# A change to a kernel

A Trainium2 kernel in raw Bass. Each change is traced through the code before it is run; then its result is given, and at the end why.

## The inputs

From the reference program:

~~~python
kernel_name = 'mk_metaformer_d1_conv_nchw1024_r4_504821'
~~~

The reference program's inputs, by name, type and shape:

~~~text
x: float32 [8, 256, 16, 16]
L0_conv_w1: float32 [8, 8]
L0_conv_b1: float32 [8]
L0_conv_gn_gamma: float32 [8]
L0_conv_gn_beta: float32 [8]
L0_conv_w_dw: float32 [8, 1, 3, 3]
L0_conv_b_dw: float32 [8]
L0_conv_w_pw: float32 [8, 8]
L0_conv_b_pw: float32 [8]
L0_conv_w_fp: float32 [8, 8]
L0_conv_b_fp: float32 [8]
L0_ffn_Wg: float32 [256, 8]
L0_ffn_W1: float32 [8, 256, 1024]
L0_ffn_b1: float32 [8, 1024]
L0_ffn_W2: float32 [8, 1024, 256]
L0_ffn_b2: float32 [8, 256]
~~~

## The kernel

This version passes the check below. Parts that the changes do not touch are left out, as marked.

~~~python
from contextlib import ExitStack
import numpy as np
import concourse.bass as bass
from concourse import mybir
ALU = mybir.AluOpType
ACT = mybir.ActivationFunctionType
AX_X = mybir.AxisListType.X
F32 = mybir.dt.float32
F16 = mybir.dt.float16
I32 = mybir.dt.int32
U32 = mybir.dt.uint32
U8 = mybir.dt.uint8
P = 128
B, C, H, W = 8, 256, 16, 16
PX = H * W
NTOK = B * PX
NBLK = NTOK // P
CG = 8
# ... lines 19 to 24 left out
TAPS = 3
E, F, TOP_K = 8, 1024, 2
DC, FC = C // P, F // P
SLOTS_MOST = NTOK * TOP_K
TILES = SLOTS_MOST // P + E - 1
TCOL = TILES + 1
TROWS = NTOK + P
EPS_C, EPS_G = 1e-6, 1e-5
XS, WS, HS, GS = 64.0, 256.0, 16.0, 16384.0
LOW = -3e38
PIECE = DC * F
EXPERT = 4 * PIECE
EARLY = 4
FIRST = SLOTS_MOST // P // E
QUARTERS = 4
NQ = E * QUARTERS
QF = F * DC // 2
NSTG = 4
QUARTERS_FIRST = QUARTERS
QUARTERS_AHEAD = QUARTERS + 1
# ... lines 45 to 51 stand in the diff
TINY = 1e-30
def _columns(widths):
    at, out = 0, {}
    for name, n in widths:
        out[name] = slice(at, at + n)
        at += n
    return out, at
CONST, NCONST = _columns([("ident", P), ("blocks", P), ("resize", H), ("own", CG),
                          ("tiles", TCOL), ("before", E * E), ("steps", NBLK), ("token", NBLK), ("rev", E),
                          ("spare", 1), ("minusrow", 1), ("spread", P), ("dft", DC * NMIX)])
C16, NC16 = _columns([("ident", P), ("earlier", P), ("ones", P), ("bias", P), ("iota", P), ("tiles", TCOL)])
PAR, NPAR = _columns([("w1", CG), ("wpw", CG), ("wdw", 9), ("b1", 1), ("gamma", 1), ("beta", 1),
                      ("bdw", 1), ("bpw", 1), ("bfp", 1), ("betarow", CG), ("wfp", CG * CG),
                      ("bpwrow", P), ("wg", HALVES * E), ("b1e", E * FC)])
def build(nc, x_tok, const, const16, params, w1, w2, b2, out):
    with ExitStack() as ctx:
        def sb(name, shape, dt=F32):
# ... lines 69 to 75 stand in the diff
        stg = late[:, 2 * (E - EARLY) * PIECE:].rearrange("p (s n) -> p s n", n=QF)
        xln_tok = late[:, 0:NBLK * C].rearrange("p (k c) -> p k c", c=C)
        o = NBLK * C
        xln_pad = late[:, o:o + NT * PAD * PAD].rearrange("p (t h w) -> p t h w", h=PAD, w=PAD)
        o += NT * PAD * PAD
        gated = late[:, o:o + NT * PX].rearrange("p (t n) -> p t n", n=PX)
# ... lines 82 to 88 stand in the diff
        xt = sb("xt", [P, NBLK, C])
        fb = sb("fb", [P, 6144])
        cst = sb("cst", [P, NCONST])
        c16 = sb("c16", [P, NC16], F16)
        par = sb("par", [P, NPAR])
        b2t = sb("b2t", [P, NBIAS, C])
        b1t = sb("b1t", [P, NBIAS, FC])
        perm = sb("perm", [P, E], U32)
        def view(at, n, dt=F32):
            v = fb[:, at:at + n]
            return v if dt is F32 else v.bitcast(dt)
        tapw = view(1024, TAPS * 96).rearrange("p (k m) -> p k m", m=96)
        coefw = view(1312, 4 * P).rearrange("p (t m) -> p t m", m=P)
        shifted = [view(at, 512) for at in (1824, 2336, 0, 512)]
        rf = view(2848, 2 * 512).rearrange("p (s n) -> p s n", s=2)
        xc = rf
        sq = view(3872, 2 * 2 * NF).rearrange("p (s n) -> p s n", s=2)
# ... lines 106 to 120 stand in the diff
        hlo = view(4608, F, F16).rearrange("p (s n) -> p s n", s=2)
        yb = view(5632, 2 * C).rearrange("p (s n) -> p s n", s=2)
        bn6 = sb("bn6", [P, NBLK, 6])
        mv = sb("mv", [P, NBLK, 2])
# ... lines 125 to 129 left out
        eps_c, eps_g = eps[:, 0:1], eps[:, 1:2]
        ones_row = sb("ones_row", [1, NT])
        w1d = view(5472, P)
        wpwd = sb("wpwd", [P, P])
        wfpd = view(5600, P)
# ... lines 135 to 142 left out
        r3 = view(5728, NT * 3).rearrange("p (t a) -> p t a", a=3)
        q3 = view(5776, NT * 6).rearrange("p (t a b) -> p t a b", a=3, b=2)
        s9 = late[:, o:o + NT * 9].rearrange("p (t a b) -> p t a b", a=3, b=3)
        dwm = sb("dwm", [P, NT])
        s2r = sb("s2r", [NT, 4, P])
        s2s = sb("s2s", [NT, 2, 16])
        s2c = sb("s2c", [P, NT])
        coef = sb("coef", [P, NT])
        bterm = sb("bterm", [P, NT])
# ... lines 152 to 159 stand in the diff
        sel16 = sb("sel16", [P, NBLK, E], F16)
# ... lines 161 to 172 stand in the diff
        gates = sb("gates", [P, TCOL])
# ... lines 174 to 180 stand in the diff
            return ps[:, 5 + s, :]
        const_in = sem("const_in")
        x_in = [sem(f"x_in{i}") for i in range(4)]
        stg_in = [sem(f"stg_in{i}") for i in range(NSTG)]
        bias_in = [sem(f"bias_in{i}") for i in range(NBIAS)]
        perm_done = sem("perm_done")
        spare_set = sem("spare_set")
        t_out = sem("t_out")
        xn_out = sem("xn_out")
        hi_done = sem("hi_done")
        x_logit_mm = sem("x_logit_mm")
        lo_done = sem("lo_done")
        dve_step = sem("dve_step")
        pad_zero = sem("pad_zero")
        ln_done = sem("ln_done")
        eps_set = sem("eps_set")
        var_c = sem("var_c")
        dev_c = sem("dev_c")
# ... lines 199 to 205 stand in the diff
        dft_done = sem("dft_done")
        sq_done = sem("sq_done")
        mag_done = sem("mag_done")
        root_done = sem("root_done")
# ... lines 210 to 224 left out
        map_done = sem("map_done")
        sig_done = sem("sig_done")
        z_done = sem("z_done")
        zt_done = sem("zt_done")
# ... lines 229 to 237 stand in the diff
        sel_done = sem("sel_done")
        prefix_mm = sem("prefix_mm")
        pay_done = sem("pay_done")
        hot_done = sem("hot_done")
        table_mm = sem("table_mm")
        table_done = sem("table_done")
        spare_zero = sem("spare_zero")
        g_in = [sem(f"g_in{i}") for i in range(UNROLL)]
        add_out = sem("add_out")
        xT_mm = sem("xT_mm")
        xT_done = sem("xT_done")
        l1_mm = sem("l1_mm")
# ... lines 250 to 255 left out
        def quarter(h, part):
            at, q = h // QUARTERS * EXPERT, h % QUARTERS
            if q < DC:
# ... lines 259 to 266 left out
        def staged(h):
            piece = stg[:, h % NSTG, :]
            return piece if h % QUARTERS < DC else piece.rearrange("p (f d) -> p f d", d=C)
        w1_dram = w1.rearrange("e (c p) f -> e p c f", p=P)
        w2_dram = w2.rearrange("e (c p) d -> e p c d", p=P)
        out_rows = out[0:NTOK, :].rearrange("(k p) c -> p k c", p=P)
        xn_dram = xn_rows[0:NTOK, :].rearrange("(k p) c -> p k c", p=P)
        x_dram = x_tok.rearrange("(k p) c -> p k c", p=P)
        col = lambda name, k=0: par[:, PAR[name].start + k:PAR[name].start + k + 1]
        cc = lambda name: cst[:, CONST[name]]
# ... lines 277 to 279 left out
        def _(sp):
            sp.dma_start(x_t := xt[:, 0:4, :], x_dram[:, 0:4, :]).then_inc(x_in[0], 16)
            sp.dma_start(par[:, :], params).then_inc(const_in, 16)
            sp.dma_start(cst[:, :], const).then_inc(const_in, 16)
            sp.dma_start(c16[:, :], const16).then_inc(const_in, 16)
            for q in range(1, 4):
# ... lines 286 to 292 stand in the diff
                    sp.reg_load(expert, perm[0:1, h // QUARTERS:h // QUARTERS + 1].bitcast(I32))
                e = sp.snap(expert, min_val=0, max_val=E - 1)
                if h >= NSTG:
                    sp.wait_ge(lo_done, h - NSTG + 1)
                q = h % QUARTERS
                if q < DC:
                    src = w1_dram[bass.ds(e, 1), :, q, :].rearrange("e p f -> (e p) f")
                else:
                    n = FC // 2
                    src = w2_dram[bass.ds(e, 1), :, (q - DC) * n:(q - DC + 1) * n, :].rearrange("e p c d -> (e p) c d")
                sp.dma_start(staged(h), src).then_inc(stg_in[h % NSTG], 16)
            tile_place, tile_expert = sp.alloc_register("tile_place"), sp.alloc_register("tile_expert")
            def biases(i):
                sp.reg_load(tile_place, texp[0:1, i:i + 1])
                at = sp.snap(tile_place, min_val=0, max_val=E - 1)
                sp.reg_load(tile_expert, perm[0:1, bass.ds(at, 1)].bitcast(I32))
                e = sp.snap(tile_expert, min_val=0, max_val=E - 1)
                if i >= NBIAS:
                    sp.wait_ge(y_done, i - NBIAS + 1)
                sp.dma_start(b1t[:, i % NBIAS, :], params[:, bass.ds(e * FC + PAR["b1e"].start, FC)])\
                    .then_inc(bias_in[i % NBIAS], 16)
# ... lines 314 to 332 stand in the diff
            for h in range(NSTG, quarters_at(0)[-1] + NSTG + 1):
                load(h)
            for n in range(1, TILES):
                if n + NBIAS - 1 < TILES:
                    biases(n + NBIAS - 1)
                for h in quarters_at(n):
                    if h + NSTG < NQ:
                        load(h + NSTG)
            sp.wait_ge(add_out, 16 * TILES)
        @block.gpsimd
# ... lines 343 to 363 stand in the diff
                    pool.wait_ge(padded, POOL_PADS)
                    pool.wait_ge(tr_copied, B)
                g.tensor_tensor(
                    out=gated[:, t].rearrange("p (h w) -> p h w", w=W), in0=xln_pad[:, t, 1:1 + H, 1:1 + W],
                    in1=sg[:, t, 0:H].unsqueeze(2).broadcast_to([P, H, W]), op=ALU.mult).then_inc(gate_row, 1)
            for t in range(DVE_GATES, NT):
                pool.wait_ge(gate_row, t + 1)
                gv = gated[:, t].rearrange("p (h w) -> p h w", w=W)
                g.tensor_tensor(out=gv, in0=gv, in1=sg[:, t, H:H + W].unsqueeze(1).broadcast_to([P, H, W]),
                                op=ALU.mult).then_inc(gate_col, 1)
            for u in range(NT // 2):
# ... lines 375 to 377 left out
                    pool.wait_ge(map_done, u - 1)
                for s in range(2):
                    t = 2 * u + s
                    g.tensor_tensor(
# ... lines 382 to 389 stand in the diff
            pool.wait_ge(xn_out, 16 * B)
            def gather(i):
                g = i % UNROLL
                if i >= UNROLL:
                    pool.wait_ge(xT_mm, i - (UNROLL - 1))
                nc.gpsimd.indirect_dma_start(
                    out=xg[:, g, :], out_offset=None, in_=xn_rows,
                    in_offset=bass.IndirectOffsetOnAxis(ap=idx[:, i:i + 1].bitcast(U32), axis=0),
                ).then_inc(g_in[g], 16)
            def add(i):
# ... lines 400 to 402 left out
                nc.gpsimd.indirect_dma_start(
                    out=out, out_offset=bass.IndirectOffsetOnAxis(ap=idx[:, i:i + 1].bitcast(U32), axis=0),
                    in_=yb[:, i % 2, :], in_offset=None, compute_op=ALU.add).then_inc(add_out, 16)
            for i in range(LEAD):
                gather(i)
            for i in range(TILES + LEAD):
# ... lines 409 to 413 left out
        def _(act):
            def split_hi(h):
                act.wait_ge(stg_in[h % NSTG], 16 * (h // NSTG + 1))
                nc.scalar.activation(quarter(h, 0), staged(h), ACT.Copy, scale=WS).then_inc(hi_done, 1)
            def deviation(dst, var, eps, done):
                nc.scalar.activation(dst, var, ACT.Sqrt, bias=eps[:, 0:1]).then_inc(done, 1)
# ... lines 420 to 425 left out
            for b in range(B):
# ... lines 427 to 435 left out
                nc.scalar.activation(xc[:, b % 2, :], ps[:, b % 2, :], ACT.Copy).then_inc(tr_copied, 1)
# ... lines 437 to 455 left out
            for g in range(2):
                n = NT // 2
                nc.scalar.activation(sg[:, g * n:(g + 1) * n, :],
                                     ps[:, 4, g * 256:(g + 1) * 256].rearrange("p (t n) -> p t n", t=n),
                                     ACT.Sigmoid, bias=col("b1"), scale=1.0 / H).then_inc(gate_sig, 1)
# ... lines 461 to 469 left out
            deviation(grs[:, :], gmv[:, :, 1], eps_g, dev_g)
            def sigmoids(u):
                act.wait_ge(map_done, u + 1)
                for t in (2 * u, 2 * u + 1):
                    if t == 0:
                        act.wait_ge(coef_done, 5)
                    if t >= 2:
# ... lines 477 to 513 stand in the diff
                if n >= 2:
                    act.wait_ge(h_done, n - 1)
                for f in range(FC):
                    a = nc.scalar.activation(hid[:, s, f * P:(f + 1) * P], h_ps(s)[:, f * P:(f + 1) * P],
                                             ACT.Gelu_apprx_tanh, bias=b1t[:, n % NBIAS, f:f + 1],
                                             scale=1.0 / (XS * WS))
                a.then_inc(gelu_done, 1)
        @block.tensor
        def _(pe):
            ident = cc("ident")
            dft = cc("dft").rearrange("p (c n) -> p c n", c=DC)
# ... lines 525 to 567 left out
            pe.wait_ge(tr_copied, B)
# ... lines 569 to 597 left out
            pe.transpose(ps[:, 5, 256:256 + NT], s2r[:, 2, :], ident[0:NT, 0:NT]).then_inc(small_mm, 1)
            taps(4)
            pe.wait_ge(small_ready, 5)
            pe.matmul(ps[:, 5, 288:288 + NT], cc("blocks"), bterm[:, :], start=True, stop=True).then_inc(small_mm, 1)
            taps(5)
            def back(b):
# ... lines 604 to 618 left out
                if b == B - 1:
# ... lines 620 to 626 left out
            for b in range(B - 2, B):
                back(b)
            pe.wait_ge(sel_done, 1)
            ones16, before16 = c16[:, C16["ones"]], c16[:, C16["earlier"]]
            selv = sel16[:, :, :].rearrange("p k e -> p (k e)")
            pre = ps[:, 5, 0:(NBLK + 1) * E].rearrange("p (k e) -> p k e", e=E)
            pe.matmul(pre[:, 0:NBLK, :], before16, sel16[:, :, :], start=True, stop=False, skip_group_check=True)
            for k in range(NBLK):
                n = NBLK - k
                m = pe.matmul(pre[:, k + 1:NBLK + 1, :], ones16,
# ... lines 637 to 657 stand in the diff
                pe.reg_load(expert[n % UNROLL], texp[0:1, n:n + 1])
            def piece(e, at, n):
                return wbytes[:, bass.ds(e * (2 * EXPERT) + 2 * at, 2 * n)].bitcast(F16)
            def step(n):
# ... lines 662 to 667 stand in the diff
                if two:
                    e2 = pe.snap(expert[(n - 2) % UNROLL], min_val=0, max_val=E - 1)
                if n < 2:
                    pe.wait_ge(xT_done, n + 1)
                else:
                    pe.wait_ge(h_done, n - 1)
                for f in range(FC):
                    for c in range(DC if one else 0):
                        pe.lower_ap(piece(e1, c * F + f * P + P - 1, 1))
                        pe.lower_ap(piece(e1, PIECE + c * F + f * P + P - 1, 1))
                    if two:
                        pe.lower_ap(piece(e2, 2 * PIECE + f * 2 * C, 2 * C))
                    for c in range(DC if one else 0):
# ... lines 681 to 683 left out
                        pe.matmul(dst, hi, xT[:, s, c * P:(c + 1) * P], start=(c == 0 and f % 4 == 0), stop=False,
                                  skip_group_check=True)
                        pe.matmul(dst, hi, xT[:, s, (2 + c) * P:(3 + c) * P], start=False, stop=False,
                                  skip_group_check=True)
                        m = pe.matmul(dst, lo, xT[:, s, c * P:(c + 1) * P], start=False, stop=(c == DC - 1),
                                      skip_group_check=True)
                        if (f, c) == (FC - 1, DC - 1):
                            m.then_inc(l1_mm, 1)
                    if two:
                        w = piece(e2, 2 * PIECE + f * 2 * C, 2 * C)
                        hi = piece(e2, 2 * PIECE + f * 2 * C, C)
                        pe.matmul(y_ps(s), hhi[:, s, f * P:(f + 1) * P], w, start=(f == 0), stop=False)
                        m = pe.matmul(y_ps(s)[:, 0:C], hlo[:, s, f * P:(f + 1) * P], hi, start=False,
# ... lines 697 to 699 left out
                    if f == 1 and n + 1 < TILES:
                        turn(n + 1)
                    if f == FC // 2 and n + 1 < TILES:
# ... lines 703 to 710 stand in the diff
            v = nc.vector
            steps = [0]
            def link(ins):
                steps[0] += 1
                ins.then_inc(dve_step, 1)
                dve.wait_ge(dve_step, steps[0])
            def split_lo(h):
                dve.wait_ge(hi_done, h + 1)
                v.scalar_tensor_tensor(out=quarter(h, 1), in0=staged(h), scalar=WS, in1=quarter(h, 0),
                                       op0=ALU.mult, op1=ALU.subtract).then_inc(lo_done, 1)
            def diag(dst, row):
                return v.tensor_tensor(out=dst.rearrange("p (g c) -> p g c", c=CG),
                                       in0=cc("blocks").rearrange("p (g c) -> p g c", c=CG),
                                       in1=row.unsqueeze(1).broadcast_to([P, P // CG, CG]), op=ALU.mult)
            v.memset(eps_c, EPS_C)
            v.memset(eps_g, EPS_G).then_inc(eps_set, 1)
            v.memset(ones_row[:, :], 1.0)
            v.memset(w1d[:, :], 1.0 / C).then_inc(small_ready, 1)
            def stats_c(b):
                if b % 2 == 0:
                    dve.wait_ge(x_in[b // 2], 16)
                for k in (2 * b, 2 * b + 1):
                    ins = v.bn_stats(bn6[:, k, :], xt[:, k, :])
                link(ins)
                for k in (2 * b, 2 * b + 1):
                    ins = v.bn_aggr(mv[:, k, :], bn6[:, k, :])
                ins.then_inc(var_c, 1)
            def norm_c(b):
                dve.wait_ge(dev_c, b + 1)
                link(v.reciprocal(rstd[:, 2 * b:2 * b + 2], dev[:, 2 * b:2 * b + 2]))
                for k in (2 * b, 2 * b + 1):
                    ins = v.tensor_scalar(xln_tok[:, k, :], xt[:, k, :], mv[:, k, 0:1], rstd[:, k:k + 1],
                                          ALU.subtract, ALU.mult)
                ins.then_inc(ln_done, 1)
            def power(t):
                dve.wait_ge(sq_done, t + 1)
                if t == 0:
                    dve.wait_ge(spare_set, 32)
                v.scalar_tensor_tensor(out=mag[:, t, :], in0=sq[:, t % 2, 0:NF], scalar=TINY, in1=sq[:, t % 2, NF:2 * NF],
                                       op0=ALU.max, op1=ALU.add).then_inc(mag_done, 1)
# ... lines 751 to 759 left out
            v.tensor_scalar(prow[:, CG:2 * CG], par[:, PAR["betarow"]], m1, None, ALU.subtract).then_inc(exp_in, 1)
# ... lines 761 to 765 left out
            link(v.tensor_tensor(out=prow[:, 4 * CG:5 * CG], in0=s1row, in1=cc("own"), op=ALU.mult))
            vcol, s1col = pcol[:, 3:4], pcol[:, 4:5]
            v.tensor_reduce(out=vcol, in_=prow[:, 3 * CG:4 * CG], axis=AX_X, op=ALU.add)
            link(v.tensor_reduce(out=s1col, in_=prow[:, 4 * CG:5 * CG], axis=AX_X, op=ALU.add))
            v.tensor_scalar(pcol[:, 5:14], par[:, PAR["wdw"]], vcol, None, ALU.mult)
            link(v.tensor_scalar(pcol[:, 14:15], vcol, col("bdw"), None, ALU.mult))
            v.scalar_tensor_tensor(out=pcol[:, 15:16], in0=s1col, scalar=col("bpw"), in1=pcol[:, 14:15],
                                   op0=ALU.mult, op1=ALU.add)
# ... lines 774 to 776 left out
            group = cc("blocks")[:, 0:P:CG]
            for k in range(TAPS * TAPS):
                ins = v.tensor_scalar(tapw[:, k % TAPS, k // TAPS * 32:k // TAPS * 32 + P // CG], group,
                                      pcol[:, 5 + k:6 + k], None, ALU.mult)
            ins.then_inc(tapw_done, 1)
            dve.wait_ge(small_mm, 1)
            for a in range(HALVES):
                v.tensor_tensor(out=wgc[:, a, :], in0=par[:, PAR["wg"].start + a * E:PAR["wg"].start + (a + 1) * E],
# ... lines 785 to 793 stand in the diff
            for b in range(2, B):
                if b + 1 < B:
                    stats_c(b + 1)
# ... lines 797 to 799 left out
            for b in (B - 2, B - 1):
# ... lines 801 to 803 left out
            v.tensor_tensor(out=xlg[:, :, :], in0=ps[:, 7, 0:NBLK * E].rearrange("p (k e) -> p k e", e=E),
                            in1=dev[:, :].unsqueeze(2).broadcast_to([P, NBLK, E]), op=ALU.mult)
            dve.wait_ge(padded, POOL_PADS)
            dve.wait_ge(tr_copied, B)
            link(v.tensor_reduce(out=tot[:, :], in_=rc[:, :, 0:H], axis=AX_X, op=ALU.add))
            v.tensor_copy(r3[:, :, 1:2], tot[:, :].unsqueeze(2))
            v.tensor_tensor(out=r3[:, :, 0:1], in0=tot[:, :].unsqueeze(2), in1=rc[:, :, H - 1:H], op=ALU.subtract)
            v.tensor_tensor(out=r3[:, :, 2:3], in0=tot[:, :].unsqueeze(2), in1=rc[:, :, 0:1], op=ALU.subtract)
            for n, c in ((0, W - 1), (1, 0)):
                v.tensor_copy(q3[:, :, 1, n:n + 1], rc[:, :, H + c:H + c + 1])
                for d, r in ((0, H - 1), (2, 0)):
                    ins = v.tensor_tensor(out=q3[:, :, d, n:n + 1], in0=rc[:, :, H + c:H + c + 1],
# ... lines 816 to 824 left out
            v.tensor_scalar(dwm[:, :], dwm[:, :], 1.0 / PX, col("bdw"), ALU.mult, ALU.add).then_inc(small_ready, 1)
# ... lines 826 to 835 left out
            v.tensor_tensor(out=row(0), in0=logits, in1=wide(0), op=ALU.subtract).then_inc(exp_in, 1)
# ... lines 837 to 852 left out
            for t in range(NT):
                ins = v.bn_aggr(gmv[:, t, :], gbn6[:, t, :])
            ins.then_inc(var_g, 1)
# ... lines 856 to 864 left out
            v.tensor_scalar(bterm[:, :], bterm[:, :], pcol[:, 15:16], None, ALU.add).then_inc(small_ready, 1)
            def weigh(t):
                if t >= 4:
                    dve.wait_ge(map_done, t // 2 - 1)
                v.tensor_scalar(coefw[:, t % 4, :], cc("blocks"), coef[:, t:t + 1], None, ALU.mult).then_inc(coef_done, 1)
# ... lines 870 to 873 left out
            v.tensor_reduce(out=fm[:, :, :], in_=mag.rearrange("p t (i j) -> p t i j", j=KW), axis=AX_X,
                            op=ALU.add).then_inc(fm_done, 1)
            dve.wait_ge(small_mm, 4)
            v.tensor_scalar(bias[:, :], ps[:, 5, 288:288 + NT], col("bfp"), None, ALU.add).then_inc(coef_done, 1)
# ... lines 878 to 881 left out
            def add_x(b):
                dve.wait_ge(zt_done, b + 1)
                v.tensor_tensor(out=xt[:, 2 * b:2 * b + 2, :], in0=ps[:, 2 + b % 2, :].rearrange("p (k c) -> p k c", c=C),
                                in1=xt[:, 2 * b:2 * b + 2, :], op=ALU.add).then_inc(t_done, 1)
            def stats_t(b):
                dve.wait_ge(t_done, b + 1)
                for k in (2 * b, 2 * b + 1):
                    ins = v.bn_stats(bn6[:, k, :], xt[:, k, :])
                link(ins)
# ... lines 891 to 903 stand in the diff
                    apply_gate(2 * b + 1)
                if b + 2 < B:
                    weigh(2 * b + 4)
                    weigh(2 * b + 5)
                if 2 <= b <= B:
# ... lines 909 to 911 left out
            link(v.tensor_tensor(out=lg[:, :, :], in0=ps[:, 4, 0:NBLK * E].rearrange("p (k e) -> p k e", e=E),
                                 in1=xlg[:, :, :], op=ALU.add))
            spread = lambda x: x.unsqueeze(2).broadcast_to([P, NBLK, E])
            rev = cc("rev").unsqueeze(1).broadcast_to([P, NBLK, E])
            source = lg
            for a in range(TOP_K):
                link(v.tensor_reduce(out=best[:, 0, :], in_=source[:, :, :], axis=AX_X, op=ALU.max))
                link(v.tensor_tensor(out=eq, in0=source[:, :, :], in1=spread(best[:, 0, :]), op=ALU.is_equal))
                link(v.tensor_tensor(out=eq, in0=eq, in1=rev, op=ALU.mult))
                link(v.tensor_reduce(out=best[:, 1, :], in_=eq, axis=AX_X, op=ALU.max))
                link(v.tensor_tensor(out=pick[:, a], in0=rev, in1=spread(best[:, 1, :]), op=ALU.is_equal))
                if a == 0:
                    source = rest
                    v.scalar_tensor_tensor(out=rest[:, :, :], in0=pick[:, 0], scalar=LOW, in1=lg[:, :, :],
                                           op0=ALU.mult, op1=ALU.add).then_inc(logit_done, 1)
                    dve.wait_ge(logit_done, 1)
# ... lines 928 to 934 stand in the diff
                                 in1=cc("steps").unsqueeze(1).broadcast_to([P, E, NBLK]), op=ALU.is_gt))
            link(v.tensor_reduce(out=tcnt[:, 0, :], in_=over, axis=AX_X, op=ALU.add))
            link(v.scalar_tensor_tensor(out=key, in0=tcnt[:, 0, :], scalar=float(E), in1=cc("rev"),
                                        op0=ALU.mult, op1=ALU.add))
            ahead = bn6[:, :, :].rearrange("p k a -> p (k a)")[:, 0:E * E].rearrange("p (e j) -> p e j", j=E)
            link(v.tensor_tensor(out=ahead, in0=key.unsqueeze(1).broadcast_to([P, E, E]),
                                 in1=key.unsqueeze(2).broadcast_to([P, E, E]), op=ALU.is_gt))
            low = view(2176 + E * NBLK, E * E).rearrange("p (e j) -> p e j", j=E)
            v.max(out=key_top, in_=key).then_inc(dve_step, 1)
            steps[0] += 1
            link(v.scalar_tensor_tensor(out=low, in0=ahead, scalar=float(P),
                                        in1=tcnt[:, 0, :].unsqueeze(1).broadcast_to([P, E, E]), op0=ALU.mult, op1=ALU.mult))
            v.max_index(out=perm[:, :], in_max=key_top, in_values=key).then_inc(perm_done, 1)
# ... lines 948 to 987 stand in the diff
            link(v.tensor_scalar(place16[:, 2], psum_pick[:, 1], GS, None, ALU.mult))
# ... lines 989 to 1002 stand in the diff
                if n >= 2:
                    dve.wait_ge(l2_mm, n - 1)
                v.tensor_scalar(hhi[:, s, :], hid[:, s, :], HS, None, ALU.mult).then_inc(hhi_done, 1)
                dve.wait_ge(hhi_done, n + 1)
                v.scalar_tensor_tensor(out=hlo[:, s, :], in0=hid[:, s, :], scalar=HS, in1=hhi[:, s, :],
                                       op0=ALU.mult, op1=ALU.subtract).then_inc(h_done, 1)
            def scaled(n):
# ... lines 1010 to 1013 left out
                    dve.wait_ge(add_out, 16 * n - 16)
                v.scalar_tensor_tensor(out=yb[:, s, :], in0=b2t[:, n % NBIAS, :], scalar=WS * HS, in1=y_ps(s)[:, C:2 * C],
                                       op0=ALU.mult, op1=ALU.add).then_inc(ylo_done, 1)
# ... lines 1017 to 1033 stand in the diff
                    scaled(n - 2)
def _constants():
    p = np.arange(P)
    c = np.zeros((P, NCONST), np.float32)
    c[:, CONST["ident"]] = np.eye(P)
# ... lines 1039 to 1042 left out
    np.add.at(resize, (lo, np.arange(H)), 1 - (pos - lo))
    np.add.at(resize, (np.minimum(lo + 1, CG - 1), np.arange(H)), pos - lo)
    c[:, CONST["resize"]] = resize[p % CG] / KW
    c[:, CONST["own"]] = p[:, None] % CG == np.arange(CG)
    c[:, CONST["tiles"]] = np.arange(TCOL)
    c[:, CONST["before"]] = (np.arange(E)[None, :] < np.arange(E)[:, None]).ravel()
    c[:, CONST["steps"]] = P * np.arange(NBLK)
    c[:, CONST["token"]] = P * np.arange(NBLK)[None, :] + p[:, None] - NTOK
    c[:, CONST["rev"]] = E - np.arange(E)
    c[:, CONST["minusrow"]] = -p[:, None]
    c[:, CONST["spare"]] = NTOK + p[:, None]
# ... lines 1054 to 1069 left out
    h[:, C16["tiles"]] = np.arange(TCOL)
# ... lines 1071 to 1104 left out
~~~

## The check

Each version is built for the chip and then run in the instruction-level simulator with its race detector on. The run must end, and the outputs must be finite and agree with the reference within bounds. A version can fail by a data race, a semaphore race, a deadlock, NaN or inf, wrong values, a read of memory that it has not written, or a refusal by the build. The simulator fills memory that was never written with NaN and refuses most reads of bytes that still belong to an earlier tile. The race detector takes semaphore waits and drains, with what follows from them, as order. Queue order serves between TensorE's matmuls and transposes, except in the row-tile case below; on another engine it does not order a compute instruction's write after an earlier compute instruction's read, whatever the distance. It also counts as data races, when nothing orders them, two engines on one PSUM bank and 32-partition quadrant, reads included; two matmuls from different row tiles of one tiling mode into one bank and quadrant; and two Pool instructions in which different Q7 cores both read or both write the same 16 partitions, the cores being counted from each operand's start partition. A wait on an engine's compute instruction covers its earlier compute instructions. Most reads of SBUF or PSUM bytes last written under another tensor's name are refused, padding included.

## Change 1, to the kernel above

~~~diff
--- before.py
+++ after.py
@@ -45,7 +45,7 @@
 UNROLL = 4
 LEAD = 3
 NBIAS = 4
-LATE_ROWS = B - 2
+SCALES_BEHIND = 5
 MULTIPLES = 1.5 * P * 2 ** 23
 DVE_GATES = 12
 POOL_PADS = 6
@@ -69,7 +69,7 @@
             return ctx.enter_context(nc.sbuf_tensor(name, shape, dt))
         def sem(name):
             return ctx.enter_context(nc.semaphore(name))
-        xn_rows = nc.dram_tensor("xn_rows", [TROWS, 2 * C], F16, kind="Internal").ap()
+        xn_rows = nc.dram_tensor("xn_rows", [TROWS, C], F32, kind="Internal").ap()
         wbytes = sb("wt", [P, 2 * (E * EXPERT + NSTG * 2 * QF)], U8)
         wt = wbytes[:, :].bitcast(F16)
         late = wt[:, EARLY * EXPERT:].bitcast(F32)
@@ -82,7 +82,7 @@
         z = gated
         o += NT * PX
         mag = late[:, o:o + NT * NF].rearrange("p (t n) -> p t n", n=NF)
-        zrow = late[:, o:o + C].bitcast(F16)
+        zrow = late[:, o:o + C]
         o += NT * NF
         sg = late[:, o:o + NT * (H + W)].rearrange("p (t n) -> p t n", n=H + W)
         o += NT * (H + W)
@@ -106,15 +106,12 @@
         sig = view(4448, 2 * PX).rearrange("p (s n) -> p s n", s=2)
         def place(n, at, size):
             return wt[:, n * EXPERT + at:n * EXPERT + at + size]
-        hot = place(1, 0, 2 * NBLK * P).rearrange("p (a r k) -> p a r k", a=TOP_K, k=NBLK)
-        by_row = place(1, 2 * NBLK * P, NBLK * P).rearrange("p (r k) -> p r k", k=NBLK)
-        by_tile = place(1, 3 * NBLK * P, 2 * NBLK * TCOL).rearrange("p (i q) -> p i q", q=2 * NBLK)
+        hot = place(1, 0, 2 * NBLK * P).rearrange("p (q r) -> p q r", r=P)
         xn = place(2, 0, EXPERT).bitcast(F32).rearrange("p (k n) -> p k n", n=C)
-        xrow = place(3, 0, EXPERT).rearrange("p (k n) -> p k n", n=2 * C)
         eq = view(1152, NBLK * E).rearrange("p (k e) -> p k e", e=E)
         rest = view(1280, NBLK * E).rearrange("p (k e) -> p k e", e=E)
-        pay = view(2400, 2 * NBLK * 4 * TCOL // 2, F16).rearrange("p (v i q) -> p v i q", v=4, i=TCOL)
-        xg = view(0, UNROLL * C, F16).rearrange("p (s n) -> p s n", s=UNROLL)
+        pay = late[:, 0:2560].bitcast(F16).rearrange("p (q v i) -> p q v i", v=4, i=TCOL)
+        xg = view(0, UNROLL * C).rearrange("p (s n) -> p s n", s=UNROLL)
         xT = view(1024, 512, F16).rearrange("p (s n) -> p s n", s=2)
         hid = view(1536, 2 * F).rearrange("p (s n) -> p s n", s=2)
         hhi = view(3584, F, F16).rearrange("p (s n) -> p s n", s=2)
@@ -152,8 +149,8 @@
         bias = sb("bias", [P, NT])
         fm = sb("fm", [P, NT, H])
         tmv = sb("tmv", [P, NBLK, 2])
-        trs = sb("trs", [P, NBLK])
         trs64 = sb("trs64", [P, NBLK])
+        minus_half = sb("minus_half", [P, NBLK])
         lg = sb("lg", [P, NBLK, E])
         best = sb("best", [P, 2, NBLK])
         sgl = sb("sgl", [P, NBLK, E])
@@ -161,12 +158,12 @@
         cnt = sb("cnt", [P, E])
         tcnt = sb("tcnt", [P, 3, E])
         slot = sb("slot", [P, NBLK, E])
-        pick = view(1664, 2 * NBLK * E).rearrange("p (a k e) -> p a k e", a=2, k=NBLK)
+        pick, picked = [late[:, at:at + 2 * NBLK * E].rearrange("p (a k e) -> p a k e", a=2, k=NBLK) for at in (2880, 3136)]
         psum_pick = sb("picked", [P, 2, 2, NBLK])
         shift64 = sb("shift64", [P, NBLK])
         place16 = sb("place16", [P, 4, 2, NBLK], F16)
-        tok16 = sb("tok16", [P, 2, NBLK], F16)
-        texpf = view(1920, TCOL * E).rearrange("p (i e) -> p i e", e=E)
+        tok16 = sb("tok16", [P, NBLK], F16)
+        texpf = late[:, 2560:2560 + TCOL * E].rearrange("p (i e) -> p i e", e=E)
         texpc = sb("texpc", [P, TCOL])
         texp = sb("texp", [P, TCOL], I32)
         idx = sb("idx", [P, TCOL], I32)
@@ -174,7 +171,7 @@
         found = sb("found", [P, TCOL])
         ps = ctx.enter_context(nc.psum_tensor("ps", [P, 8, 512], F32))
         QB, WB = [6, 7], [0, 1]
-        xT_ps = ps[:, 0, 0:256].bitcast(F16)
+        xT_ps = ps[:, 0, 0:256]
         def h_ps(s):
             return ps[:, 1 + 2 * s:3 + 2 * s, :].rearrange("p b n -> p (b n)")
         def y_ps(s):
@@ -199,7 +196,6 @@
         var_g = sem("var_g")
         dev_g = sem("dev_g")
         var_t = sem("var_t")
-        dev_t = sem("dev_t")
         tr_done = sem("tr_done")
         tr_copied = sem("tr_copied")
         padded = sem("padded")
@@ -229,9 +225,8 @@
         t_done = sem("t_done")
         xn_done = sem("xn_done")
         trs_done = sem("trs_done")
-        tables_set = sem("tables_set")
-        xhi_done = sem("xhi_done")
-        xlo_done = sem("xlo_done")
+        pool_step = sem("pool_step")
+        xThi_done = sem("xThi_done")
         logit_mm = sem("logit_mm")
         logit_done = sem("logit_done")
         sigl_done = sem("sigl_done")
@@ -286,7 +281,7 @@
                 sp.dma_start(xt[:, 4 * q:4 * q + 4, :], x_dram[:, 4 * q:4 * q + 4, :]).then_inc(x_in[q], 16)
             sp.wait_ge(spare_zero, 1)
             sp.dma_start(xn_rows[NTOK:TROWS, :], zrow).then_inc(spare_set, 16)
-            sp.dma_start(out[NTOK:TROWS, :], zrow.bitcast(F32)).then_inc(spare_set, 16)
+            sp.dma_start(out[NTOK:TROWS, :], zrow).then_inc(spare_set, 16)
             place, expert = sp.alloc_register("place"), sp.alloc_register("expert")
             def load(h):
                 if h % QUARTERS == 0:
@@ -314,19 +309,18 @@
                 sp.dma_start(b2t[:, i % NBIAS, :], b2[0:1, bass.ds(e * C, C)].broadcast_to([P, C]))\
                     .then_inc(bias_in[i % NBIAS], 16)
             def rows_out(b):
-                sp.wait_ge(xhi_done, 2 * b + 2)
-                sp.wait_ge(xlo_done, 2 * b + 2)
-                sp.dma_start(xn_dram[:, 2 * b:2 * b + 2, :], xrow[:, 2 * b:2 * b + 2, :]).then_inc(xn_out, 16)
+                sp.wait_ge(xn_done, 2 * b + 2)
+                sp.dma_start(xn_dram[:, 2 * b:2 * b + 2, :], xn[:, 2 * b:2 * b + 2, :]).then_inc(xn_out, 16)
             for b in range(B):
                 sp.wait_ge(t_done, b + 1)
                 sp.dma_start(out_rows[:, 2 * b:2 * b + 2, :], xt[:, 2 * b:2 * b + 2, :]).then_inc(t_out, 16)
-            for b in range(B - NSTG + 1):
-                rows_out(b)
+                if b == B - 2:
+                    for early in range(B - 1):
+                        rows_out(early)
             sp.wait_ge(perm_done, 1)
             for h in range(NSTG):
                 load(h)
-                if h + 1 < NSTG:
-                    rows_out(B - NSTG + 1 + h)
+            rows_out(B - 1)
             sp.wait_ge(table_done, 2)
             for i in range(NBIAS):
                 biases(i)
@@ -343,21 +337,25 @@
         def _(pool):
             nc.gpsimd.memset(late[:, NBLK * C:NBLK * C + NT * PAD * PAD], 0.0).then_inc(pad_zero, 1)
             nc.gpsimd.memset(zrow, 0.0).then_inc(spare_zero, 1)
+            nc.gpsimd.memset(minus_half[:, :], -0.5)
             nc.gpsimd.memset(fb[:, 1824:2848], 0.0)
             nc.gpsimd.memset(fb[:, 0:1024], 0.0).then_inc(pad_zero, 1)
             g = nc.gpsimd
             pool.wait_ge(pad_zero, 2)
-            def rows_lo(b):
-                for k in (2 * b, 2 * b + 1):
-                    pool.wait_ge(xhi_done, k + 1)
-                    g.tensor_tensor(out=xrow[:, k, C:2 * C], in0=xn[:, k, :], in1=xrow[:, k, 0:C],
-                                    op=ALU.subtract).then_inc(xlo_done, 1)
+            def scales(b):
+                at = slice(2 * b, 2 * b + 2)
+                pool.wait_ge(var_t, b + 1)
+                g.tensor_scalar(shift64[:, at], tmv[:, at, 0], -1.0, None, ALU.mult)
+                g.tensor_scalar(trs64[:, at], tmv[:, at, 1], EPS_G, 1.0 / XS ** 2, ALU.add, ALU.mult).then_inc(pool_step, 1)
+                pool.wait_ge(pool_step, 2 * b + 1)
+                g.tensor_tensor(out=trs64[:, at], in0=trs64[:, at], in1=minus_half[:, at], op=ALU.pow)\
+                    .then_inc(pool_step, 1)
+                pool.wait_ge(pool_step, 2 * b + 2)
+                g.tensor_tensor(out=shift64[:, at], in0=shift64[:, at], in1=trs64[:, at], op=ALU.mult).then_inc(trs_done, 1)
             for b in range(POOL_PADS):
                 pool.wait_ge(tr_copied, b + 1)
                 g.tensor_copy(inner(2 * b, 2), xc[:, b % 2, :].rearrange("p (t h w) -> p t h w", t=2, w=W))\
                     .then_inc(padded, 1)
-            g.tensor_scalar(by_row, c16[:, C16["iota"]].unsqueeze(2).broadcast_to([P, P, NBLK]), -1.0, 0.0,
-                            ALU.mult, ALU.add).then_inc(tables_set, 1)
             for t in range(NT):
                 pool.wait_ge(gate_sig, t // CG + 1)
                 if t == 0:
@@ -382,8 +380,10 @@
                         out=rf[:, u % 2, s * PX:(s + 1) * PX].rearrange("p (i j) -> p i j", j=W),
                         in0=cc("resize").unsqueeze(2).broadcast_to([P, H, W]),
                         in1=fm[:, t, :].unsqueeze(1).broadcast_to([P, H, W]), op=ALU.mult).then_inc(rf_done, 1)
-            for b in range(B):
-                rows_lo(b)
+                if u >= SCALES_BEHIND:
+                    scales(u - SCALES_BEHIND)
+            for b in range(B - SCALES_BEHIND, B):
+                scales(b)
             pool.wait_ge(table_done, 1)
             pool.wait_ge(spare_set, 32)
             pool.wait_ge(t_out, 16 * B)
@@ -477,37 +477,37 @@
                         act.wait_ge(z_done, t - 1)
                     nc.scalar.activation(sig[:, t % 2, :], ps[:, WB[u % 2], (t % 2) * PX:(t % 2 + 1) * PX],
                                          ACT.Sigmoid, bias=bias[:, t:t + 1]).then_inc(sig_done, 1)
-            def rows_hi(b):
-                act.wait_ge(trs_done, 1 if b < LATE_ROWS else 2)
+            def rows(b):
+                act.wait_ge(trs_done, b + 1)
                 for k in (2 * b, 2 * b + 1):
                     nc.scalar.activation(xn[:, k, :], xt[:, k, :], ACT.Identity, bias=shift64[:, k:k + 1],
                                          scale=trs64[:, k:k + 1]).then_inc(xn_done, 1)
-                for k in (2 * b, 2 * b + 1):
-                    act.wait_ge(xn_done, k + 1)
-                    nc.scalar.activation(xrow[:, k, 0:C], xn[:, k, :], ACT.Copy).then_inc(xhi_done, 1)
-            def deviations(b, n):
-                act.wait_ge(var_t, b + n)
-                deviation(trs[:, 2 * b:2 * (b + n)], tmv[:, 2 * b:2 * (b + n), 1], eps_g, dev_t)
+            def turned_hi(n):
+                act.wait_ge(xT_mm, n + 1)
+                if n >= 2:
+                    act.wait_ge(l1_mm, n - 1)
+                nc.scalar.activation(xT[:, n % 2, 0:C], xT_ps, ACT.Copy).then_inc(xThi_done, 1)
             for u in range(B):
                 sigmoids(u)
                 if u in (0, 1, 4, 5):
                     shift(u + 4 if u < 2 else u + 2)
-            deviations(0, LATE_ROWS)
-            for b in range(LATE_ROWS - 1):
-                rows_hi(b)
-            deviations(LATE_ROWS, B - LATE_ROWS)
-            for b in range(LATE_ROWS - 1, B):
-                rows_hi(b)
-            act.wait_ge(logit_done, 2)
-            nc.scalar.activation(sgl[:, :, :], lg[:, :, :], ACT.Sigmoid).then_inc(sigl_done, 1)
+                if u > SCALES_BEHIND:
+                    rows(u - SCALES_BEHIND - 1)
+            for b in range(B - SCALES_BEHIND - 1, B):
+                rows(b)
             for h in range(QUARTERS_FIRST):
                 split_hi(h)
+            act.wait_ge(logit_done, 2)
+            nc.scalar.activation(sgl[:, :, :], lg[:, :, :], ACT.Sigmoid, scale=1.0 / XS).then_inc(sigl_done, 1)
             nc.scalar.activation(scrap[:, :], eps_c, ACT.Gelu_apprx_tanh)
+            turned_hi(0)
             for n in range(TILES):
                 s = n % 2
-                if n == 0:
-                    act.wait_ge(table_mm, 2)
+                if n + 1 < TILES:
+                    turned_hi(n + 1)
                 for h in quarters_at(n):
+                    if h == QUARTERS:
+                        act.wait_ge(table_mm, 2)
                     split_hi(h)
                 act.wait_ge(bias_in[n % NBIAS], 32 * (n // NBIAS + 1))
                 act.wait_ge(l1_mm, n + 1)
@@ -637,21 +637,20 @@
                               sel16[:, k:k + 1, :].broadcast_to([P, n, E]), start=False, stop=(k == NBLK - 1),
                               skip_group_check=True)
             m.then_inc(prefix_mm, 1)
-            def table(v, bank):
+            def table(v, n, bank):
                 for k in range(2 * NBLK):
                     if k % NBLK == 0:
-                        pe.wait_ge(hot_done, k // NBLK + 1 if v == 0 else 3)
-                    m = pe.matmul(ps[:, bank, 0:2 * TCOL], hot[:, k // NBLK, :, k % NBLK], pay[:, v:v + 2, :, k],
+                        pe.wait_ge(hot_done, k // NBLK + 1 if v == 1 else 3)
+                    m = pe.matmul(ps[:, bank, 0:n * TCOL], hot[:, k, :], pay[:, k, v:v + n, :].rearrange("p v i -> p (v i)"),
                                   start=(k == 0), stop=(k == 2 * NBLK - 1))
                 m.then_inc(table_mm, 1)
-            table(0, 7)
+            table(1, 1, 7)
             pe.wait_ge(table_done, 2)
-            ident16 = c16[:, C16["ident"]]
             def turn(n):
                 g = n % UNROLL
                 pe.wait_ge(g_in[g], 16 * (n // UNROLL) + 16)
-                for c in range(4):
-                    m = pe.transpose(xT_ps[:, c * P:(c + 1) * P], xg[:, g, c * P:(c + 1) * P], ident16)
+                for c in range(DC):
+                    m = pe.transpose(xT_ps[:, c * P:(c + 1) * P], xg[:, g, c * P:(c + 1) * P], ident)
                 m.then_inc(xT_mm, 1)
             expert = [pe.alloc_register(f"expert{n}") for n in range(UNROLL)]
             def load_expert(n):
@@ -662,6 +661,8 @@
                 s = n % 2
                 one, two = n < TILES, n >= 2
                 if n % FIRST == 0 and n < FIRST * E:
+                    pe.wait_ge(lo_done, QUARTERS * (n // FIRST) + DC)
+                if n % FIRST == 2 and n < FIRST * E:
                     pe.wait_ge(lo_done, QUARTERS * (n // FIRST + 1))
                 if one:
                     e1 = pe.snap(expert[n % UNROLL], min_val=0, max_val=E - 1)
@@ -703,8 +704,9 @@
                         load_expert(n + 1)
             turn(0)
             load_expert(0)
-            table(2, 6)
             for n in range(TILES + 2):
+                if n == 2:
+                    table(2, 2, 6)
                 step(n)
         @block.vector
         def _(dve):
@@ -785,9 +787,7 @@
                                 in1=ps[:, 5, 0:E], op=ALU.subtract)
             diag(w1d[:, :], par[:, PAR["w1"]]).then_inc(small_ready, 1)
             diag(wpwd[:, :], par[:, PAR["wpw"]])
-            v.tensor_copy(tok16[:, :, :], cc("token").unsqueeze(1).broadcast_to([P, TOP_K, NBLK]))
-            v.tensor_scalar(by_tile, c16[:, C16["tiles"]].unsqueeze(2).broadcast_to([P, TCOL, 2 * NBLK]), float(P), None,
-                            ALU.mult)
+            v.tensor_copy(tok16[:, :], cc("token"))
             link(v.tensor_reduce(out=prow[:, 5 * CG:6 * CG], in_=par[:, PAR["wfp"]].rearrange("p (o c) -> p o c", c=CG),
                                  axis=AX_X, op=ALU.add))
             diag(wfpd[:, :], prow[:, 5 * CG:6 * CG])
@@ -891,13 +891,6 @@
                 for k in (2 * b, 2 * b + 1):
                     ins = v.bn_aggr(tmv[:, k, :], bn6[:, k, :])
                 ins.then_inc(var_t, 1)
-            def invert(b, n):
-                dve.wait_ge(dev_t, 1 if b == 0 else 2)
-                at = slice(2 * b, 2 * (b + n))
-                link(v.reciprocal(trs[:, at], trs[:, at]))
-                link(v.tensor_scalar(trs64[:, at], trs[:, at], XS, None, ALU.mult))
-                v.scalar_tensor_tensor(out=shift64[:, at], in0=tmv[:, at, 0], scalar=-1.0, in1=trs64[:, at],
-                                       op0=ALU.mult, op1=ALU.mult).then_inc(trs_done, 1)
             for b in range(B + 2):
                 if b < B:
                     apply_gate(2 * b)
@@ -928,7 +921,6 @@
             v.tensor_tensor(out=sel16[:, :, :], in0=pick[:, 0], in1=pick[:, 1], op=ALU.add).then_inc(sel_done, 1)
             add_x(B - 1)
             stats_t(B - 1)
-            invert(0, LATE_ROWS)
             dve.wait_ge(prefix_mm, 1)
             over = view(2176, E * NBLK).rearrange("p (e k) -> p e k", k=NBLK)
             link(v.tensor_tensor(out=over, in0=ps[:, 5, NBLK * E:(NBLK + 1) * E].unsqueeze(2).broadcast_to([P, E, NBLK]),
@@ -948,40 +940,52 @@
             link(v.tensor_reduce(out=tcnt[:, 1, :], in_=low, axis=AX_X, op=ALU.add))
             link(v.tensor_tensor(out=slot[:, :, :], in0=ps[:, 5, 0:NBLK * E].rearrange("p (k e) -> p k e", e=E),
                                  in1=tcnt[:, 1, :].unsqueeze(1).broadcast_to([P, NBLK, E]), op=ALU.add))
-            picked = view(1152, 2 * NBLK * E).rearrange("p (a k e) -> p a k e", a=2, k=NBLK)
             def choose(dst, src):
                 link(v.tensor_tensor(out=picked, in0=pick, in1=src.unsqueeze(1).broadcast_to([P, TOP_K, NBLK, E]),
                                      op=ALU.mult))
                 link(v.tensor_reduce(out=dst, in_=picked, axis=AX_X, op=ALU.add))
             choose(psum_pick[:, 0], slot[:, :, :])
-            link(v.tensor_scalar(found[:, 0:2 * NBLK].rearrange("p (a k) -> p a k", a=TOP_K), psum_pick[:, 0],
-                                 -(P - 1) / 2, MULTIPLES, ALU.add, ALU.add))
             near = found[:, 0:2 * NBLK].rearrange("p (a k) -> p a k", a=TOP_K)
-            v.tensor_scalar(place16[:, 1], near, MULTIPLES, None, ALU.subtract)
-            link(v.scalar_tensor_tensor(out=place16[:, 0], in0=near, scalar=MULTIPLES, in1=psum_pick[:, 0],
+            minus_row = gates[:, 0:2 * NBLK].rearrange("p (a k) -> p a k", a=TOP_K)
+            link(v.tensor_scalar(near, psum_pick[:, 0], -(P - 1) / 2, MULTIPLES, ALU.add, ALU.add))
+            v.tensor_scalar(place16[:, 1], near, MULTIPLES, 1.0 / P, ALU.subtract, ALU.mult)
+            link(v.scalar_tensor_tensor(out=minus_row, in0=near, scalar=MULTIPLES, in1=psum_pick[:, 0],
                                         op0=ALU.subtract, op1=ALU.subtract))
+            iota16, tiles16 = c16[:, C16["iota"]], c16[:, C16["tiles"]]
+            over_tiles = lambda x, n: x.unsqueeze(2).broadcast_to([P, n, TCOL])
             flat = lambda x: x.rearrange("p a k -> p (a k)")
-            over_tiles = lambda x: flat(x).unsqueeze(1).broadcast_to([P, TCOL, 2 * NBLK])
-            dve.wait_ge(tables_set, 1)
-            link(v.tensor_tensor(out=pay[:, 0], in0=by_tile, in1=over_tiles(place16[:, 1]), op=ALU.is_equal))
-            v.tensor_tensor(out=pay[:, 1], in0=pay[:, 0], in1=over_tiles(tok16[:, :, :]), op=ALU.mult)
+            link(v.tensor_scalar(place16[:, 0], minus_row, -1.0, None, ALU.mult))
+            v.tensor_tensor(out=pay[:, :, 0, :], in0=tiles16.unsqueeze(1).broadcast_to([P, 2 * NBLK, TCOL]),
+                            in1=over_tiles(flat(place16[:, 1]), 2 * NBLK), op=ALU.is_equal).then_inc(pay_done, 1)
             for a in range(TOP_K):
-                v.tensor_tensor(out=hot[:, a], in0=by_row, in1=place16[:, 0, a].unsqueeze(1).broadcast_to([P, P, NBLK]),
-                                op=ALU.is_equal).then_inc(hot_done, 1)
-            invert(LATE_ROWS, B - LATE_ROWS)
-            dve.wait_ge(table_mm, 1)
-            link(v.tensor_scalar(found[:, :], ps[:, 7, TCOL:2 * TCOL], cc("spare"), None, ALU.add))
-            v.scalar_tensor_tensor(out=idx[:, :], in0=ps[:, 7, 0:TCOL], scalar=cc("minusrow"), in1=found[:, :],
-                                   op0=ALU.mult, op1=ALU.add).then_inc(table_done, 1)
+                half = slice(a * NBLK, (a + 1) * NBLK)
+                v.tensor_tensor(out=hot[:, half, :], in0=iota16.unsqueeze(1).broadcast_to([P, NBLK, P]),
+                                in1=place16[:, 0, a].unsqueeze(2).broadcast_to([P, NBLK, P]), op=ALU.is_equal)
+                dve.wait_ge(pay_done, 1)
+                v.tensor_tensor(out=pay[:, half, 1, :], in0=pay[:, half, 0, :], in1=over_tiles(tok16[:, :], NBLK),
+                                op=ALU.mult).then_inc(hot_done, 1)
             link(v.scalar_tensor_tensor(out=tcnt[:, 2, :], in0=tcnt[:, 1, :], scalar=1.0 / P, in1=tcnt[:, 0, :],
                                         op0=ALU.mult, op1=ALU.add))
+            dve.wait_ge(trs_done, B)
+            v.tensor_tensor(out=lg[:, :, :], in0=lg[:, :, :], in1=trs64[:, :].unsqueeze(2).broadcast_to([P, NBLK, E]),
+                            op=ALU.mult).then_inc(logit_done, 1)
+            dve.wait_ge(table_mm, 1)
+            link(v.scalar_tensor_tensor(out=found[:, :], in0=ps[:, 7, 0:TCOL], scalar=0.0,
+                                        in1=cc("minusrow").broadcast_to([P, TCOL]), op0=ALU.is_lt, op1=ALU.mult))
+            v.scalar_tensor_tensor(out=idx[:, :], in0=ps[:, 7, 0:TCOL], scalar=cc("spare"), in1=found[:, :],
+                                   op0=ALU.add, op1=ALU.add).then_inc(table_done, 1)
             link(v.tensor_tensor(out=texpf[:, :, :], in0=cc("tiles").unsqueeze(2).broadcast_to([P, TCOL, E]),
                                  in1=tcnt[:, 2, :].unsqueeze(1).broadcast_to([P, TCOL, E]), op=ALU.is_ge))
             link(v.tensor_reduce(out=texpc[:, :], in_=texpf[:, :, :], axis=AX_X, op=ALU.add))
             v.tensor_scalar(texp[:, :], texpc[:, :], float(E - 1), None, ALU.min).then_inc(table_done, 1)
-            v.tensor_tensor(out=lg[:, :, :], in0=lg[:, :, :], in1=trs[:, :].unsqueeze(2).broadcast_to([P, NBLK, E]),
-                            op=ALU.mult).then_inc(logit_done, 1)
-            for h in range(QUARTERS_FIRST):
+            def rows_T(n):
+                dve.wait_ge(xThi_done, n + 1)
+                at = xT[:, n % 2, :]
+                v.tensor_tensor(out=at[:, C:2 * C], in0=xT_ps, in1=at[:, 0:C], op=ALU.subtract).then_inc(xT_done, 1)
+            for h in range(DC):
+                split_lo(h)
+            rows_T(0)
+            for h in range(DC, QUARTERS_FIRST):
                 split_lo(h)
             dve.wait_ge(sigl_done, 1)
             choose(psum_pick[:, 1], sgl[:, :, :])
@@ -989,14 +993,9 @@
             link(v.scalar_tensor_tensor(out=place16[:, 3], in0=psum_pick[:, 1], scalar=GS, in1=place16[:, 2],
                                         op0=ALU.mult, op1=ALU.subtract))
             for n in (2, 3):
-                ins = v.tensor_tensor(out=pay[:, n], in0=pay[:, 0], in1=over_tiles(place16[:, n]), op=ALU.mult)
+                ins = v.tensor_tensor(out=pay[:, :, n, :], in0=pay[:, :, 0, :], in1=over_tiles(flat(place16[:, n]), 2 * NBLK),
+                                      op=ALU.mult)
             ins.then_inc(hot_done, 1)
-            def rows_T(n):
-                s = n % 2
-                dve.wait_ge(xT_mm, n + 1)
-                if n >= 2:
-                    dve.wait_ge(l1_mm, n - 1)
-                v.tensor_copy(xT[:, s, :], xT_ps).then_inc(xT_done, 1)
             def halves(n):
                 s = n % 2
                 dve.wait_ge(gelu_done, n + 1)
@@ -1017,17 +1016,17 @@
                 dve.wait_ge(ylo_done, n + 1)
                 v.tensor_tensor_reduce(out=yb[:, s, :], in0=y_ps(s)[:, 0:C], in1=yb[:, s, :], scale=gates[:, n:n + 1],
                                        scalar=0.0, op0=ALU.add, op1=ALU.add, accum_out=s2c[:, 0:1]).then_inc(y_done, 1)
-            rows_T(0)
-            dve.wait_ge(table_mm, 2)
-            unscale = 1.0 / (GS * WS * HS)
-            link(v.tensor_scalar(gates[:, :], ps[:, 6, 0:TCOL], unscale, None, ALU.mult))
-            link(v.scalar_tensor_tensor(out=gates[:, :], in0=ps[:, 6, TCOL:2 * TCOL], scalar=unscale, in1=gates[:, :],
-                                        op0=ALU.mult, op1=ALU.add))
             for n in range(TILES + 2):
+                if n == 2:
+                    dve.wait_ge(table_mm, 2)
+                    unscale = 1.0 / (GS * WS * HS)
+                    link(v.tensor_scalar(gates[:, :], ps[:, 6, 0:TCOL], unscale, None, ALU.mult))
+                    link(v.scalar_tensor_tensor(out=gates[:, :], in0=ps[:, 6, TCOL:2 * TCOL], scalar=unscale,
+                                                in1=gates[:, :], op0=ALU.mult, op1=ALU.add))
+                if 1 <= n <= TILES:
+                    halves(n - 1)
                 if n + 1 < TILES:
                     rows_T(n + 1)
-                if 1 <= n <= TILES:
-                    halves(n - 1)
                 for h in quarters_at(n):
                     split_lo(h)
                 if n >= 2:
~~~

### Trace

1. The diff, hunk by hunk.
 - `LATE_ROWS` goes and `SCALES_BEHIND = 5` comes. `xn_rows` becomes [TROWS, C] F32, the same 1024 bytes per row. `zrow` becomes F32.
 - `hot` becomes (q r) in expert place 1. `by_row`, `by_tile` and `xrow` go. `pay`, `texpf`, `pick` and `picked` move from `fb` into `late`. `xg` becomes F32 at `fb` 0:1024.
 - `trs` goes, `minus_half` comes, `tok16` shrinks to [P, NBLK], and `xT_ps` becomes F32 in bank 0.
 - Semaphores: `dev_t`, `tables_set`, `xhi_done`, `xlo_done` go; `pool_step`, `xThi_done` come.
 - SP: `rows_out` waits on `xn_done`. Pool: `scales`. ACT: `rows`, `turned_hi`. PE: `table(1,1,7)`, `table(2,2,6)` at n = 2, fp32 transposes. DVE: payload, index, `rows_T`, gates at n = 2.

2. Sizes. B=8, NT=16 (`NT // 2` Pool trips pair with B), NBLK=16, TILES=32+7=39, TCOL=40, DC=2, F=1024, PIECE=2048, EXPERT=8192 fp16. `hot` is 2·16·128 = 4096 fp16, inside place 1. `pay` has 32·4·40 = 5120 fp16 = 2560 fp32 words. `texpf` fills 2560:2880, `pick` 2880:3136, `picked` 3136:3392. All lie in `late` 0:4096, which is `xln_tok`, NBLK·C = 4096 words. No overlap among them.

3. Are those `late` words still in use as `xln_tok`? Its readers are the forward transposes, which come before `tr_copied` B, and the DFT matmuls, which come before `sq_done` NT; DVE runs `dve.wait_ge(tr_copied, B)` and, in `power`, waits for `sq_done` NT long before `pick`. `late` starts at EARLY·EXPERT, so words 0:4096 are expert place 4. Quarters of place 4 are written by `split_hi(16..19)`. FIRST=4; those fall in `quarters_at` of a loop trip well past the first ones.

4. Who reads `pay` late? `table(2, 2, 6)` reads all of `hot` (place 1) and planes 2 and 3 of `pay` (place 4), now issued at n = 2 of PE. The first quarter over place 1 is h=4, guarded by `if h == QUARTERS: act.wait_ge(table_mm, 2)`. Later quarters follow on ACT in order, and `split_lo` follows `hi_done`. Places 2 and 3: `xn` holds place 2, and place 2 is overwritten at h≥8 by ACT. Its DMA readers are `rows_out(0)` to `rows_out(7)`; `xn_out` is waited for by Pool before gathers; xT_mm follows that, and ACT's `turned_hi` waits `xT_mm`. Closed.

5. Deadlock question: table_mm 2 against PE step n<2. PE at n=2 waits for `hot_done` 3, produced by DVE after `sigl_done`, `logit_done` 2 and `choose`, before DVE's tile loop. ACT gives `sigl_done` before `turned_hi(0)`. DVE before that does `rows_T(0)`, which waits `xThi_done` 1, which ACT gives at `turned_hi(0)`, after sigmoid, which waits `logit_done` 2. DVE gives `logit_done` 2 before `rows_T(0)`. Consistent. Then `split_lo(2..3)` needs `hi_done` 3, 4, done before the sigmoid.

6. ACT's split_hi(0..3) precedes the sigmoid and waits `stg_in`; SP loads them after `perm_done`. Place 0 is not scratch for `pay`. SP's `load(h)` for h<NSTG has no `lo_done` wait. Closed. After that SP runs `rows_out(7)`, which waits `xn_done` 16; ACT gives all of these before `split_hi`. Closed.

7. If `quarters_at(n)` first gives h=4 at ACT trip n: ACT waits `table_mm` 2 before it does gelu n. PE's table is at its n = 2, needing steps 0 and 1. Step 1 contains `turn(2)` (f==1, n+1=2). ACT at trip n=0 does `turned_hi(1)`, then quarters, then `gelu(0)`. If h=4 came at n=0: PE step 0 needs `xT_done` 1; step 1 needs `xT_done` 2, from DVE `rows_T(1)` in trip 0, needing `xThi_done` 2, given by `turned_hi(1)` before the wait. `rows_T(1)` precedes DVE `split_lo` and any `halves`. PE steps 0 and 1 need no `h_done`; `lo_done` 2 at n=0 comes from `split_lo(0..1)`. `n % FIRST == 0` does not hit 1. Step 1's `turn(2)` writes bank 0, after a wait in a left-out line (before `turn` at f==1 no wait is printed, `turn` only waits `g_in`). Step n then waits `xT_done` n+1 for n<2, which covers xT_ps reads of turn n. So the table is reached: no cycle. `turned_hi(2)` sits in ACT trip 1. `table(2,2,6)` writes bank 6.

8. Bank 6 is `y_ps` or `h_ps` territory? `h_ps(0)` is banks 1-2, `h_ps(1)` 3-4, `y_ps` returns `ps[:, 5 + s, :]`, banks 5 and 6. y_ps(1) is first written at step 3; step 2 writes bank 5. DVE reads bank 6 for gates in its trip 2, before `halves(1)`, and step 3 waits `h_done` 2, which `halves(1)` supplies after. Closed. Bank 5: DVE reads of `pre` precede by far.

9. PE order at step n≥2: `pe.wait_ge(h_done, n - 1)`; xT readiness for n≥2 must also hold. In the old code, DVE did `rows_T(n + 1)` before `halves(n - 1)`, so `h_done` n-1 (`halves(n-2)`, trip n-1) came after `rows_T(n)`, trip n-1, and its wait covered `xT_done`. Now trip n-1 runs `halves(n-2)` first, then `rows_T(n)`. Does step n's wait on `h_done` n-1 still cover `rows_T(n)`'s write? `h_done` reaches n-1 at the end of `halves(n-2)`, and `rows_T(n)` is the next DVE instruction, after it. For n=2: `h_done` ≥ 1 comes from `halves(0)` in trip 1; `rows_T(2)` is issued later in trip 1 and writes `xT[:, 0, C:2C]`.

10. What else could order it? PE in step n reads `xT[:, s, (2 + c) * P:...]` right after `hi`, and the printed branch is `if n < 2: pe.wait_ge(xT_done, n + 1) else: pe.wait_ge(h_done, n - 1)`. Lines 681-683 are left out, in the c loop, apparently defining `dst`, `hi` and `lo`; lines 697-699 follow the second matmul. For n = 2, the table first waits `hot_done` 3, given before DVE's tile loop, so it does not help. `lo_done` at n=2 wants QUARTERS·1 = 4, already given before the loop. At n=4, `lo_done` 4+2 = 6 comes from `split_lo(5)` in DVE's trip 0, ahead of `rows_T(4)`, so it does not cover it, and n=3 has no such wait.

11. Could `turn(n)` order it indirectly? `turn(n)` writes bank 0 in step n-1, and `rows_T(n)` reads it after; PE only observes that through `xT_done` or something later. `turn(n+1)` in step n at f==1 also overwrites bank 0 while `rows_T(n)` may still be reading `xT_ps`: the same missing order, and a PE/DVE conflict in bank 0. ACT's `turned_hi(n)` writes the hi half; PE's only link to it in step n is through DVE's `xT_done`, so that is unordered too.

12. The ordering elsewhere. `l1_mm` guards the slot reuse of xT in `turned_hi` (`l1_mm` ≥ n-1), and `rows_T` gets it through `xThi_done`. Pool `scales`: `pool_step` counts 2b+1 then 2b+2 with waits between; `shift64`'s first write precedes a waited Pool instruction. `minus_half` is set before `pad_zero` 2, which is waited for. `found` at DVE: `hot·pay` value v=1 is token−NTOK in fp16, integers within 2048, exact; empty slots give 0 so `is_lt` yields 0 and idx = spare. Filled: token−NTOK + NTOK + p − p. Correct. `place16[:,1]` is tile number, exact.

13. Forecast. The riskiest change is the swap of `halves(n - 1)` and `rows_T(n + 1)` with the step's wait left at `h_done` n-1. From step 2 on, nothing printed orders the PE reads of `xT` after DVE's `rows_T(n)` or the bank-0 rewrite after its read. The race detector should report a data race first; the left-out lines are the remaining doubt.

Verdict before the run: it fails with a data race (chance of passing: 14 in 100).

### Result

The version failed with a data race.

~~~text
RaceCondition: Single-core race (core 0)
READ(fb) without proper synchronization with prior op WRITE(fb) which is Activation instruction #131, but this READ is only synchronized with Activation instructions through #130.
Prior Instruction I-2020 : ACT Activation wait:S[l1_mm]>=1 out=[dt.float16@fb_set+2048:[[12288, 128], [1, 256]]] in=[dt.float32@ps_set:[[4096, 128], [1, 256]], 0, 1, 0] func=ActivationFunctionType.Copy  update:S[xThi_done]++1
Current Instruction I-3282 :  PE Matmult out=[dt.float32@ps_set+512:[[4096, 128], [1, 128]]] in=[dt.float16@fb_set+2048:[[12288, 128], [1, 128]], dt.float16@wt_set:R[PE_tmp_3270][[73728, 128], [1, 128]]] start_tensor_calc=True stop_tensor_calc=False tile_size=(128, 128) tile_position=(0, 0) 
~~~

## Trying a fix

Steps 9 to 11 found this. ACT's I-2020, which waits for `l1_mm` at 1, is `turned_hi(2)`; PE's I-3282 is step 2 reading `xT[:, 0, 0:P]`. Waiting on `xT_done` n + 1 orders both halves and bank 0, and keeps the new DVE order.

~~~diff
--- before.py
+++ after.py
@@ -669,7 +669,7 @@
                 if two:
                     e2 = pe.snap(expert[(n - 2) % UNROLL], min_val=0, max_val=E - 1)
-                if n < 2:
+                if one:
                     pe.wait_ge(xT_done, n + 1)
-                else:
+                if n >= 2:
                     pe.wait_ge(h_done, n - 1)
                 for f in range(FC):
~~~

`rows_T(n)` follows `turned_hi(n)` through `xThi_done`, so the wait covers both writes of `xT` and both reads of bank 0. It needs `turn(n)` from step n - 1 and `l1_mm` n - 1 from step n - 2, so no cycle forms. The last two steps have no tile and skip it. A fault hidden later, in the gates at n = 2 or in left-out lines, is the remaining risk, and a modest one. Chance of passing: 85 in 100.

The patched version passed the check.

The run confirms that the added wait orders `xT` and bank 0, with no deadlock; the patched version was not run on a chip. It cures the fault and gives up nothing of the change: while `one` holds, `xT_done` n + 1 already implies `h_done` n - 1, so the second wait adds no order. "The last two steps have no tile" is false as worded: they have no first-layer tile, but still run the second layer of tile n - 2.

## Why change 1 failed

The check's rule that a wait on an engine's compute instruction covers its earlier compute instructions, and none later, decides this. Before the change, `rows_T(n)` wrote all of `xT` ahead of `halves(n - 2)`, so `h_done` covered it. A chip could be harmed: the Trainium skill's architecture page says that engines synchronise only through semaphores, so stale activations could enter the matmul.

The trace in hindsight. Steps 9 to 11 decided it. Step 9 found `h_done` n-1 reached before `rows_T(n)`, and step 11 extended this to ACT's hi half, "so that is unordered too", which is the pair reported. Step 13 led with DVE's lo half; the message names the hi half.

Step 11's second hazard, `turn(n+1)` rewriting bank 0 under `rows_T(n)`, has the same missing wait. The patched version does not have it, because `xT_done` n + 1 stands ahead of that turn.

Step 7's "after a wait in a left-out line" is a guess; what orders `turn(2)` there is the printed `xT_done` 2 wait of step 1. Step 3 rested partly on the left-out transposes. The patched version's pass is consistent with the closures of steps 4 to 8 and 12.

To carry over. When two blocks swap places on one engine, or part of a write moves to another engine, recheck each access on another engine that waits only on the block that used to come last: its semaphore may no longer cover the other block's reads and writes.
